# A change to a kernel

A Trainium2 kernel in Tile for eight cores. Each change is traced through the code before it is run; then its result is given, and at the end why.

## The inputs

From the reference program:

~~~python
kernel_name = 'mk_adj_resnorm_d4_adj_r2_c16883'
~~~

The reference program's inputs, by name, type and shape, before any split over the cores:

~~~text
x: bfloat16 [32, 256, 256]
adj: bfloat16 [32, 256, 256]
nodemask: bfloat16 [32, 256]
L0_gnn_W: bfloat16 [256, 512]
L1_gnn_W1: bfloat16 [512, 256]
L1_gnn_b1: bfloat16 [512]
L1_gnn_gamma: bfloat16 [512]
L1_gnn_beta: bfloat16 [512]
L1_gnn_W2: bfloat16 [256, 512]
L1_gnn_b2: bfloat16 [256]
L2_gnn_Wqk: bfloat16 [256, 512]
L2_gnn_Wv: bfloat16 [256, 256]
L3_gnn_Wv: bfloat16 [256, 256]
L3_gnn_bv: bfloat16 [256]
L3_gnn_aw: bfloat16 [512, 1]
L3_gnn_ab: bfloat16 [1]
L3_gnn_Wk: bfloat16 [3, 256, 256]
L3_gnn_bk: bfloat16 [3, 256]
~~~

## The kernel

This version passes the check below.

~~~python
import concourse.tile as tile
import concourse.bass as bass
from concourse import mybir
from concourse.libnrt import (
    PhysicalAddress,
    get_dma_mask_from_physical,
    logical_to_physical_core_id,
)
ACT = mybir.ActivationFunctionType
ALU = mybir.AluOpType
AX = mybir.AxisListType
ET = mybir.EngineType
BF = mybir.dt.bfloat16
F32 = mybir.dt.float32
NB = 4
LN_EPS = 1e-5
KEEP = ("AHT", "PT", "rows", "am", "x4")
def input_shard_spec():
    ax = ("core_a", "core_b", "hbm")
    return {"x": (ax, None, None), "adj": (ax, None, None), "nodemask": (ax, None)}
def kernel(tc, ins, outs):
    nc = tc.nc
    V, S, G, T, SP = nc.vector, nc.scalar, nc.gpsimd, nc.tensor, nc.sync
    out = outs[0]
    with (
        tc.sbuf_pool(name="w", bufs=1) as wp,
        tc.sbuf_pool(name="sb", bufs=1) as sb,
        tc.psum_pool(name="ps", bufs=8) as pp,
        nc.allow_non_contiguous_dma(reason="small parameter vectors"),
    ):
        lands = [wp.tile([128, 8, 2, 256], BF, name=f"land{b}") for b in range(NB)]
        body(tc, nc, V, S, G, T, SP, ins, out, wp, sb, pp, lands)
def body(tc, nc, V, S, G, T, SP, ins, out, wp, sb, pp, lands):
    def ps(shape=(128, 2, 256)):
        return pp.tile(list(shape), F32, name="ps", tag="ps")
    x2d = ins["x"][:, :, :].rearrange("b i f -> (b i) f")
    a2d = ins["adj"][:, :, :].rearrange("b i f -> (b i) f")
    aT = wp.tile([128, 2, NB * 256], BF, name="aT")
    xT = wp.tile([128, 2, NB * 256], BF, name="xT")
    SP.dma_start(out=aT[:], in_=a2d, transpose=True)
    an = wp.tile([128, NB, 2, 256], BF, name="an")
    xn = wp.tile([128, NB, 2, 256], BF, name="xn")
    S.dma_start(out=an[:].rearrange("p b c f -> p (b c) f"),
                in_=a2d.rearrange("(t p) f -> p t f", p=128))
    SP.dma_start(out=xT[:], in_=x2d, transpose=True)
    S.dma_start(out=xn[:].rearrange("p b c f -> p (b c) f"),
                in_=x2d.rearrange("(t p) f -> p t f", p=128))
    W0T = wp.tile([128, 4, 256], BF, name="W0T")
    SP.dma_start(out=W0T[:], in_=ins["L0_gnn_W"][:, :], transpose=True)
    W1T = wp.tile([128, 2, 512], BF, name="W1T")
    SP.dma_start(out=W1T[:], in_=ins["L1_gnn_W1"][:, :], transpose=True)
    W2T = wp.tile([128, 4, 256], BF, name="W2T")
    SP.dma_start(out=W2T[:], in_=ins["L1_gnn_W2"][:, :], transpose=True)
    WqkT = wp.tile([128, 4, 256], BF, name="WqkT")
    SP.dma_start(out=WqkT[:], in_=ins["L2_gnn_Wqk"][:, :], transpose=True)
    Wv3T = wp.tile([128, 2, 256], BF, name="Wv3T")
    SP.dma_start(out=Wv3T[:], in_=ins["L3_gnn_Wv"][:, :], transpose=True)
    Wv2 = wp.tile([128, 2, 256], BF, name="Wv2")
    G.dma_start(out=Wv2[:], in_=ins["L2_gnn_Wv"][:, :].rearrange("(c p) o -> p c o", p=128))
    Wk = wp.tile([128, 3, 2, 256], BF, name="Wk")
    G.dma_start(out=Wk[:].rearrange("p k c o -> p (k c) o"),
                in_=ins["L3_gnn_Wk"][:, :, :].rearrange("k (c p) o -> p (k c) o", p=128))
    b1 = wp.tile([1, 512], BF, name="b1")
    G.dma_start(out=b1[:], in_=ins["L1_gnn_b1"][:].unsqueeze(0))
    gam = wp.tile([128, 4], BF, name="gam")
    G.dma_start(out=gam[:], in_=ins["L1_gnn_gamma"][:].rearrange("(c p) -> p c", p=128))
    bet = wp.tile([128, 4], BF, name="bet")
    G.dma_start(out=bet[:], in_=ins["L1_gnn_beta"][:].rearrange("(c p) -> p c", p=128))
    rhs2 = wp.tile([2, 256], BF, name="rhs2")
    G.dma_start(out=rhs2[1:2, :], in_=ins["L1_gnn_b2"][:].unsqueeze(0))
    bk = wp.tile([1, 3, 256], BF, name="bk")
    G.dma_start(out=bk[:], in_=ins["L3_gnn_bk"][:, :].unsqueeze(0))
    aw = wp.tile([128, 4], BF, name="aw")
    G.dma_start(out=aw[:], in_=ins["L3_gnn_aw"][:, 0].rearrange("(c p) -> p c", p=128))
    bv = wp.tile([128, 2], BF, name="bv")
    G.dma_start(out=bv[:], in_=ins["L3_gnn_bv"][:].rearrange("(c p) -> p c", p=128))
    ab = wp.tile([128, 1], BF, name="ab")
    G.dma_start(out=ab[:], in_=ins["L3_gnn_ab"][:].unsqueeze(0).to_broadcast([128, 1]))
    mrow = wp.tile([128, NB, 256], BF, name="mrow")
    G.dma_start(out=mrow[:], in_=ins["nodemask"][:, :].unsqueeze(0).to_broadcast([128, NB, 256]))
    mcol = wp.tile([128, NB, 2], BF, name="mcol")
    G.dma_start(out=mcol[:].rearrange("p b c -> p (b c)"),
                in_=ins["nodemask"][:, :].rearrange("b (c p) -> p (b c)", p=128))
    ones = wp.tile([128, 128], BF, name="ones")
    V.memset(ones[:], 1.0)
    ident = wp.tile([128, 128], BF, name="ident")
    G.affine_select(out=ident[:], in_=ones[:], pattern=[[-1, 128]], compare_op=ALU.is_equal,
                    fill=0.0, base=0, channel_multiplier=1)
    mhalf = wp.tile([128, 2], F32, name="mhalf")
    V.memset(mhalf[:], -0.5)
    W2g = wp.tile([128, 4, 256], BF, name="W2g")
    for c in range(4):
        V.tensor_scalar(W2g[:, c, :], W2T[:, c, :], gam[:, c:c + 1], None, ALU.mult)
    pbw = ps((1, 256))
    for c in range(4):
        T.matmul(pbw[:], lhsT=bet[:, c:c + 1], rhs=W2T[:, c, :], start=c == 0, stop=c == 3)
    S.activation(rhs2[0:1, :], pbw[:], ACT.Copy)
    pC = ps()
    for fc in range(2):
        for d in range(2):
            T.matmul(pC[:, fc, :], lhsT=WqkT[:, d, fc * 128:(fc + 1) * 128], rhs=WqkT[:, 2 + d, :],
                     start=d == 0, stop=d == 1)
    Cm = wp.tile([128, 2, 256], BF, name="Cm")
    S.activation(Cm[:], pC[:], ACT.Copy, scale=1.0 / 16.0)
    pa = ps((128, 2, 2))
    for fc in range(2):
        for h in range(2):
            for oc in range(2):
                T.matmul(pa[:, fc, h:h + 1], lhsT=Wv3T[:, oc, fc * 128:(fc + 1) * 128],
                         rhs=aw[:, 2 * h + oc:2 * h + oc + 1], start=oc == 0, stop=oc == 1)
    a12 = wp.tile([128, 2, 2], BF, name="a12")
    V.tensor_copy(a12[:], pa[:])
    a2bc = wp.tile([128, 2, 128], BF, name="a2bc")
    for fc in range(2):
        V.tensor_copy(a2bc[:, fc, :], a12[:, fc, 1:2].to_broadcast([128, 128]))
    bvb = wp.tile([128, 2, 128], BF, name="bvb")
    for oc in range(2):
        V.tensor_copy(bvb[:, oc, :], bv[:, oc:oc + 1].to_broadcast([128, 128]))
    pc_ = ps((128, 1))
    for c in range(4):
        T.matmul(pc_[:], lhsT=bvb[:, c % 2, :], rhs=aw[:, c:c + 1], start=c == 0, stop=c == 3)
    ccol = wp.tile([128, 1], F32, name="ccol")
    V.tensor_tensor(ccol[:], pc_[:], ab[:], ALU.add)
    bks = wp.tile([1, 256], BF, name="bks")
    bk01 = wp.tile([1, 256], F32, name="bk01")
    V.tensor_tensor(bk01[:], bk[:, 0, :], bk[:, 1, :], ALU.add)
    V.tensor_tensor(bks[:], bk01[:], bk[:, 2, :], ALU.add)
    st = [dict() for _ in range(NB)]
    def t_(b, name, shape, dt=BF):
        bufs = 4 if name in KEEP else (2 if name in ("AH", "HT", "BH") else 3)
        return sb.tile(list(shape), dt, name=f"{name}_{b}", tag=name, bufs=bufs)
    def aTb(b, jc):
        return aT[:, jc, b * 256:(b + 1) * 256]
    def prep(b):
        d = st[b]
        HT = t_(b, "HT", (128, 2, 256))
        Be = t_(b, "Be", (128, 2), F32)
        for e in range(2):
            V.tensor_scalar(HT[:, e, :], aTb(b, e), 0.0, None, ALU.not_equal, ALU.add,
                            accum_out=Be[:, e:e + 1])
        pd = ps((128, 4))
        for c in range(2):
            for e in range(2):
                T.matmul(pd[:, c:c + 1], lhsT=aT[:, e, b * 256 + c * 128:b * 256 + (c + 1) * 128],
                         rhs=ones[:, 0:1], start=e == 0, stop=e == 1)
        for c in range(2):
            for e in range(2):
                T.matmul(pd[:, 2 + c:3 + c], lhsT=HT[:, e, c * 128:(c + 1) * 128],
                         rhs=aT[:, e, b * 256:b * 256 + 1], start=e == 0, stop=e == 1)
        dg = t_(b, "dg", (128, 4), F32)
        V.tensor_scalar(dg[:, 0:2], pd[:, 0:2], 1e-6, None, ALU.max)
        V.tensor_scalar(dg[:, 2:4], pd[:, 2:4], 1e-30, None, ALU.max)
        di = t_(b, "di", (128, 4), F32)
        V.reciprocal(di[:], dg[:])
        dn = t_(b, "dn", (128, 2), F32)
        V.scalar_tensor_tensor(dn[:], pd[:, 2:4], 0.0, di[:, 2:4], ALU.is_gt, ALU.mult)
        Bm = t_(b, "Bm", (128, 2), F32)
        V.tensor_scalar(Bm[:], Be[:], 1.0, None, ALU.max)
        Bi = t_(b, "Bi", (128, 2), F32)
        V.reciprocal(Bi[:], Bm[:])
        BH = t_(b, "BH", (128, 2, 256))
        for e in range(2):
            V.tensor_scalar(BH[:, e, :], HT[:, e, :], Bi[:, e:e + 1], None, ALU.mult)
        AH = t_(b, "AH", (128, 2, 2, 256))
        for c in range(2):
            V.tensor_scalar(AH[:, c, 0, :], an[:, b, c, :], di[:, c:c + 1], None, ALU.mult)
            V.tensor_scalar(AH[:, c, 1, :], an[:, b, c, :], 0.0, dn[:, c:c + 1],
                            ALU.not_equal, ALU.mult)
        AHT = t_(b, "AHT", (128, 2, 2, 2, 128))
        SP.dma_start(out=AHT[:].rearrange("p c t j i -> p (c t j) i"),
                     in_=AH[:].rearrange("p c t j -> p (c t j)"), transpose=True)
        d["AHT"] = AHT
        pP = ps()
        for c in range(2):
            for e in range(2):
                T.matmul(pP[:, c, :], lhsT=BH[:, e, c * 128:(c + 1) * 128], rhs=AHT[:, :, 1, e, :],
                         start=e == 0, stop=e == 1)
        PT = t_(b, "PT", (128, 2, 256))
        S.activation(PT[:], pP[:], ACT.Copy)
        d["PT"] = PT
        pr = ps((1, 256))
        for c in range(2):
            T.matmul(pr[:], lhsT=ones[:, 0:1], rhs=PT[:, c, :], start=c == 0, stop=c == 1)
        rows = t_(b, "rows", (2, 256))
        V.memset(rows[:], 1.0)
        S.activation(rows[0:1, :], pr[:], ACT.Copy)
        d["rows"] = rows
        am = t_(b, "am", (128, 2, 256))
        for j in range(2):
            V.scalar_tensor_tensor(am[:, j, :], aTb(b, j), mcol[:, b, j:j + 1], mrow[:, b, :],
                                   ALU.mult, ALU.mult)
        d["am"] = am
    def stats_norm(b, nm, t, dst, n=256):
        bs = t_(b, nm + "bs", (128, 2, 6), F32)
        mv = t_(b, nm + "mv", (128, 2, 2), F32)
        for c in range(2):
            V.bn_stats(bs[:, c, :], t[:, c, :])
        for c in range(2):
            V.bn_aggr(mv[:, c, :], bs[:, c, :])
        ve = t_(b, nm + "ve", (128, 2), F32)
        V.tensor_scalar(ve[:], mv[:, :, 1], LN_EPS, None, ALU.add)
        rs = t_(b, nm + "rs", (128, 2), F32)
        G.tensor_tensor(rs[:], ve[:], mhalf[:], ALU.pow)
        for c in range(2):
            V.tensor_scalar(dst[:, c, :], t[:, c, :], mv[:, c, 0:1], rs[:, c:c + 1],
                            ALU.subtract, ALU.mult)
    def L0(b):
        d = st[b]
        pA, pY = ps(), ps()
        for c in range(2):
            for k in range(2):
                lt = xT[:, k, b * 256 + c * 128:b * 256 + (c + 1) * 128]
                T.matmul(pY[:, c, :], lhsT=lt, rhs=W0T[:, 2 + k, :], start=k == 0, stop=k == 1)
        y = t_(b, "y", (128, 2, 256))
        S.activation(y[:], pY[:], ACT.Copy)
        for c in range(2):
            for k in range(2):
                lt = xT[:, k, b * 256 + c * 128:b * 256 + (c + 1) * 128]
                T.matmul(pA[:, c, :], lhsT=lt, rhs=W0T[:, k, :], start=k == 0, stop=False)
            for j in range(2):
                T.matmul(pA[:, c, :], lhsT=d["AHT"][:, c, 0, j, :], rhs=y[:, j, :],
                         start=False, stop=j == 1)
        t0 = t_(b, "t0", (128, 2, 256))
        V.scalar_tensor_tensor(t0[:], pA[:], 0.0, xn[:, b, :, :], ALU.max, ALU.add)
        x1 = t_(b, "x1", (128, 2, 256))
        stats_norm(b, "l0", t0, x1)
        d["x1"] = x1
    def L1(b):
        d = st[b]
        x1, PT = d["x1"], d["PT"]
        pU = ps()
        for f in range(2):
            for c in range(2):
                T.matmul(pU[:, f, :], lhsT=x1[:, c, f * 128:(f + 1) * 128], rhs=PT[:, c, :],
                         start=c == 0, stop=c == 1)
        uT = t_(b, "uT", (128, 2, 256))
        S.activation(uT[:], pU[:], ACT.Copy)
        r = t_(b, "r", (128, 2, 512))
        for c in range(2):
            pH = ps((128, 512))
            for f in range(2):
                T.matmul(pH[:], lhsT=uT[:, f, c * 128:(c + 1) * 128], rhs=W1T[:, f, :],
                         start=f == 0, stop=False)
            T.matmul(pH[:], lhsT=ones[0:1, :], rhs=b1[:], start=False, stop=True)
            S.activation(r[:, c, :], pH[:], ACT.Relu)
        hn = t_(b, "hn", (128, 2, 512))
        stats_norm(b, "l1a", r, hn, 512)
        ph = t_(b, "ph", (128, 4, 256))
        for q in range(2):
            pQ = ps()
            for hh in range(2):
                h = 2 * q + hh
                for c in range(2):
                    T.matmul(pQ[:, hh, :], lhsT=hn[:, c, h * 128:(h + 1) * 128], rhs=PT[:, c, :],
                             start=c == 0, stop=c == 1)
            S.activation(ph[:, 2 * q:2 * q + 2, :], pQ[:], ACT.Copy)
        pO = ps()
        for c in range(2):
            for h in range(4):
                T.matmul(pO[:, c, :], lhsT=ph[:, h, c * 128:(c + 1) * 128], rhs=W2g[:, h, :],
                         start=h == 0, stop=False)
            T.matmul(pO[:, c, :], lhsT=d["rows"][:, c * 128:(c + 1) * 128], rhs=rhs2[:],
                     start=False, stop=True)
        t1 = t_(b, "t1", (128, 2, 256))
        V.scalar_tensor_tensor(t1[:], x1[:], 2.0, pO[:], ALU.mult, ALU.add)
        x2 = t_(b, "x2", (128, 2, 256))
        stats_norm(b, "l1b", t1, x2)
        d["x2"] = x2
    def transp(b, src, nm):
        pT = ps()
        for f in range(2):
            for c in range(2):
                T.matmul(pT[:, f, c * 128:(c + 1) * 128], lhsT=src[:, c, f * 128:(f + 1) * 128],
                         rhs=ident[:], start=True, stop=True)
        dst = t_(b, nm, (128, 2, 256))
        S.activation(dst[:], pT[:], ACT.Copy)
        return dst
    def L2(b):
        d = st[b]
        x2, am = d["x2"], d["am"]
        x2T = transp(b, x2, "x2T")
        pG = ps()
        for f in range(2):
            for j in range(2):
                T.matmul(pG[:, f, :], lhsT=x2[:, j, f * 128:(f + 1) * 128], rhs=am[:, j, :],
                         start=j == 0, stop=j == 1)
        ag = t_(b, "ag", (128, 2, 256))
        S.activation(ag[:], pG[:], ACT.Copy)
        pZ = ps()
        for f in range(2):
            for k in range(2):
                T.matmul(pZ[:, f, :], lhsT=Cm[:, k, f * 128:(f + 1) * 128], rhs=x2T[:, k, :],
                         start=k == 0, stop=k == 1)
        pr = t_(b, "pr", (128, 2, 256))
        V.tensor_tensor(pr[:], pZ[:], ag[:], ALU.mult)
        pW = ps((128, 260))
        for f in range(2):
            T.matmul(pW[:, 0:256], lhsT=ones[:], rhs=pr[:, f, :], start=f == 0, stop=f == 1)
        for c in range(2):
            for f in range(2):
                T.matmul(pW[:, 256 + c:257 + c], lhsT=pr[:, f, c * 128:(c + 1) * 128],
                         rhs=ones[:, 0:1], start=f == 0, stop=f == 1)
        nm = t_(b, "nm", (128, 1), F32)
        V.tensor_reduce(nm[:], pW[:, 0:256], AX.X, ALU.max, negate=True)
        ej = t_(b, "ej", (128, 256))
        es = t_(b, "es", (128, 1), F32)
        S.activation(ej[:], pW[:, 0:256], ACT.Exp, bias=nm[:], accum_out=es[:])
        ec = t_(b, "ec", (128, 2), F32)
        S.activation(ec[:], pW[:, 256:258], ACT.Exp, bias=nm[:])
        ri = t_(b, "ri", (128, 1), F32)
        V.reciprocal(ri[:], es[:])
        p = t_(b, "p", (128, 2), F32)
        V.tensor_scalar(p[:], ec[:], ri[:], None, ALU.mult)
        pV = ps()
        for c in range(2):
            for k in range(2):
                T.matmul(pV[:, c, :], lhsT=x2T[:, k, c * 128:(c + 1) * 128], rhs=Wv2[:, k, :],
                         start=k == 0, stop=k == 1)
        t2 = t_(b, "t2", (128, 2, 256))
        for c in range(2):
            V.scalar_tensor_tensor(t2[:, c, :], pV[:, c, :], p[:, c:c + 1], x2[:, c, :],
                                   ALU.mult, ALU.add)
        x3 = t_(b, "x3", (128, 2, 256))
        stats_norm(b, "l2", t2, x3)
        d["x3"] = x3
    def L3(b):
        d = st[b]
        x3 = d["x3"]
        x3T = transp(b, x3, "x3T")
        pS = ps((128, 260))
        for k in range(2):
            T.matmul(pS[:, 0:256], lhsT=a2bc[:, k, :], rhs=x3T[:, k, :], start=k == 0, stop=k == 1)
        for j in range(2):
            for k in range(2):
                T.matmul(pS[:, 256 + j:257 + j], lhsT=x3T[:, k, j * 128:(j + 1) * 128],
                         rhs=a12[:, k, 0:1], start=k == 0, stop=k == 1)
        sj = t_(b, "sj", (128, 4), F32)
        V.tensor_scalar(sj[:, 0:2], pS[:, 256:258], ccol[:], None, ALU.add)
        V.tensor_scalar(sj[:, 2:4], pS[:, 256:258], ccol[:], 0.2, ALU.add, ALU.mult)
        E = t_(b, "E", (128, 2, 2, 256))
        for j in range(2):
            S.activation(E[:, 0, j, :], pS[:, 0:256], ACT.Exp, bias=sj[:, j:j + 1])
            S.activation(E[:, 1, j, :], pS[:, 0:256], ACT.Exp, bias=sj[:, 2 + j:3 + j], scale=0.2)
        Em = t_(b, "Em", (128, 2, 256))
        V.tensor_tensor(Em[:], E[:, 0, :, :], E[:, 1, :, :], ALU.max)
        al = t_(b, "al", (128, 2, 256))
        V.tensor_tensor(al[:], Em[:], aT[:, :, b * 256:(b + 1) * 256], ALU.mult)
        def xw(k, bias):
            p = ps()
            for c in range(2):
                for f in range(2):
                    T.matmul(p[:, c, :], lhsT=x3T[:, f, c * 128:(c + 1) * 128], rhs=Wk[:, k, f, :],
                             start=f == 0, stop=(f == 1 and not bias))
                if bias:
                    T.matmul(p[:, c, :], lhsT=ones[0:1, :], rhs=bks[:], start=False, stop=True)
            dst = t_(b, f"xw{k}", (128, 2, 256))
            S.activation(dst[:], p[:], ACT.Copy)
            return dst
        y2 = xw(2, False)
        B1 = xw(1, False)
        B0 = xw(0, True)
        pR = ps((128, 2))
        for c in range(2):
            for j in range(2):
                T.matmul(pR[:, c:c + 1], lhsT=al[:, j, c * 128:(c + 1) * 128], rhs=ones[:, 0:1],
                         start=j == 0, stop=j == 1)
        rr = t_(b, "rr", (128, 2), F32)
        V.tensor_scalar(rr[:], pR[:], 1e-12, None, ALU.add)
        ri = t_(b, "ri3", (128, 2), F32)
        V.reciprocal(ri[:], rr[:])
        def prop(src, base, nm, dt):
            p = ps()
            for c in range(2):
                for j in range(2):
                    T.matmul(p[:, c, :], lhsT=al[:, j, c * 128:(c + 1) * 128], rhs=src[:, j, :],
                             start=j == 0, stop=j == 1)
            dst = t_(b, nm, (128, 2, 256), dt)
            for c in range(2):
                V.scalar_tensor_tensor(dst[:, c, :], p[:, c, :], ri[:, c:c + 1], base[:, c, :],
                                       ALU.mult, ALU.add)
            return dst
        y1 = prop(y2, B1, "y1", BF)
        hh = prop(y1, B0, "hh", BF)
        t3 = t_(b, "t3", (128, 2, 256))
        V.scalar_tensor_tensor(t3[:], hh[:], 0.0, x3[:], ALU.max, ALU.add)
        x4 = t_(b, "x4", (128, 2, 256))
        stats_norm(b, "l3", t3, x4)
        d["x4"] = x4
    def send(b, tcc):
        x4 = st[b]["x4"]
        land = lands[b]
        for arm in tc.SwitchCoreId([ET.Pool, ET.SP], n=256):
            base = arm.logical - arm.logical % 8
            rank = arm.logical % 8
            phys = [logical_to_physical_core_id(base + r, arm.node_id_4, trn_type="TRN2")
                    for r in range(8)]
            masks = [get_dma_mask_from_physical(phys[r], phys[0]) for r in range(8)]
            if rank == 0:
                if b == 0:
                    tcc.wait_entry_barrier(synchronizes=[l[:] for l in lands])
                tcc.wait_inc(tcc.sems[b], sum(bin(m).count("1") for m in masks[1:]),
                             acquire=[land[:]])
                ov = out[:, :, :].rearrange("(r b) (c p) f -> b c p r f", b=NB, p=128)
                for c in range(2):
                    SP.dma_start(out=ov[b, c][:, 0:1, :], in_=x4[:, c:c + 1, :])
                    SP.dma_start(out=ov[b, c][:, 1:8, :], in_=land[:, 1:8, c, :])
            else:
                pa = PhysicalAddress.from_phys(phys[0], node_id=arm.node_id_4)
                tcc.remote_dma(land[:, rank, :, :], x4[:], remote_sem=tcc.sems[b],
                               pid=pa.pnc, routing_id=pa.rid, dma_engine_mask=masks[rank])
    for b in range(NB):
        prep(b)
    L0(0)
    L1(0)
    for l in lands:
        G.tensor_copy(l[:, 0, 0, 0:2], st[0]["x2"][:, 0, 0:2])
    with tc.collective(
        replica_groups=[list(range(8))],
        shared_outs=[l[:] for l in lands],
        sems=NB,
    ) as tcc:
        for b in range(NB):
            if b:
                L0(b)
                L1(b)
            L2(b)
            L3(b)
            send(b, tcc)
~~~

## The check

Each version is built for the chip and then run in the instruction-level simulator with its race detector on. The run must end, and the outputs must be finite and agree with the reference within bounds. A version can fail by a data race, a semaphore race, a deadlock, NaN or inf, wrong values, a read of memory that it has not written, or a refusal by the build. The simulator fills memory that was never written with NaN and refuses most reads of bytes that still belong to an earlier tile. Tile gives a tile its slot at its first write; tiles of one tag take their slots in the order in which the code first writes them, while other ready work may be reordered; a deadlock over slots is found when the kernel is built. The race detector takes semaphore waits and drains, with what follows from them, as order. Queue order serves between TensorE's matmuls and transposes, except in the row-tile case below; on another engine it does not order a compute instruction's write after an earlier compute instruction's read, whatever the distance. It also counts as data races, when nothing orders them, two engines on one PSUM bank and 32-partition quadrant, reads included; two matmuls from different row tiles of one tiling mode into one bank and quadrant; and two Pool instructions in which different Q7 cores both read or both write the same 16 partitions, the cores being counted from each operand's start partition. A wait on an engine's compute instruction covers its earlier compute instructions. Most reads of SBUF or PSUM bytes last written under another tensor's name are refused, padding included.

## Change 1, to the kernel above

~~~diff
--- before.py
+++ after.py
@@ -14,7 +14,6 @@
 F32 = mybir.dt.float32
 NB = 4
 LN_EPS = 1e-5
-KEEP = ("AHT", "PT", "rows", "am", "x4")
 def input_shard_spec():
     ax = ("core_a", "core_b", "hbm")
     return {"x": (ax, None, None), "adj": (ax, None, None), "nodemask": (ax, None)}
@@ -33,20 +32,41 @@
 def body(tc, nc, V, S, G, T, SP, ins, out, wp, sb, pp, lands):
     def ps(shape=(128, 2, 256)):
         return pp.tile(list(shape), F32, name="ps", tag="ps")
+    ones = wp.tile([128, 128], BF, name="ones")
+    V.memset(ones[:], 1.0)
+    ident = wp.tile([128, 128], BF, name="ident")
+    G.affine_select(out=ident[:], in_=ones[:], pattern=[[-1, 128]], compare_op=ALU.is_equal,
+                    fill=0.0, base=0, channel_multiplier=1)
+    mhalf = wp.tile([128, 2], F32, name="mhalf")
+    V.memset(mhalf[:], -0.5)
+    orow = wp.tile([1, 256], BF, name="orow")
+    V.memset(orow[:], 1.0)
+    zo3 = wp.tile([3, 1], F32, name="zo3")
+    V.memset(zo3[:], 1.0)
+    V.memset(zo3[0:2, :], 0.0)
+    e2 = wp.tile([1, 3], BF, name="e2")
+    V.memset(e2[:], 0.0)
+    V.memset(e2[:, 2:3], 1.0)
+    neg3 = wp.tile([128, 3], BF, name="neg3")
+    V.memset(neg3[:], 0.0)
+    V.memset(neg3[:, 1:2], -1.0)
+    betL = wp.tile([128, 4, 3], BF, name="betL")
+    V.memset(betL[:], 0.0)
     x2d = ins["x"][:, :, :].rearrange("b i f -> (b i) f")
     a2d = ins["adj"][:, :, :].rearrange("b i f -> (b i) f")
-    aT = wp.tile([128, 2, NB * 256], BF, name="aT")
-    xT = wp.tile([128, 2, NB * 256], BF, name="xT")
-    SP.dma_start(out=aT[:], in_=a2d, transpose=True)
-    an = wp.tile([128, NB, 2, 256], BF, name="an")
-    xn = wp.tile([128, NB, 2, 256], BF, name="xn")
-    S.dma_start(out=an[:].rearrange("p b c f -> p (b c) f"),
-                in_=a2d.rearrange("(t p) f -> p t f", p=128))
-    SP.dma_start(out=xT[:], in_=x2d, transpose=True)
-    S.dma_start(out=xn[:].rearrange("p b c f -> p (b c) f"),
-                in_=x2d.rearrange("(t p) f -> p t f", p=128))
+    aT = [wp.tile([128, 2, 512], BF, name=f"aT{h}") for h in range(2)]
+    xT = [wp.tile([128, 2, 512], BF, name=f"xT{h}") for h in range(2)]
+    an = [wp.tile([128, 4, 256], BF, name=f"an{h}") for h in range(2)]
+    xn = [wp.tile([128, 4, 256], BF, name=f"xn{h}") for h in range(2)]
     W0T = wp.tile([128, 4, 256], BF, name="W0T")
-    SP.dma_start(out=W0T[:], in_=ins["L0_gnn_W"][:, :], transpose=True)
+    for h in range(2):
+        r = slice(h * 512, (h + 1) * 512)
+        SP.dma_start(out=aT[h][:], in_=a2d[r, :], transpose=True)
+        S.dma_start(out=an[h][:], in_=a2d[r, :].rearrange("(t p) f -> p t f", p=128))
+        SP.dma_start(out=xT[h][:], in_=x2d[r, :], transpose=True)
+        if h == 0:
+            SP.dma_start(out=W0T[:], in_=ins["L0_gnn_W"][:, :], transpose=True)
+        S.dma_start(out=xn[h][:], in_=x2d[r, :].rearrange("(t p) f -> p t f", p=128))
     W1T = wp.tile([128, 2, 512], BF, name="W1T")
     SP.dma_start(out=W1T[:], in_=ins["L1_gnn_W1"][:, :], transpose=True)
     W2T = wp.tile([128, 4, 256], BF, name="W2T")
@@ -56,82 +76,59 @@
     Wv3T = wp.tile([128, 2, 256], BF, name="Wv3T")
     SP.dma_start(out=Wv3T[:], in_=ins["L3_gnn_Wv"][:, :], transpose=True)
     Wv2 = wp.tile([128, 2, 256], BF, name="Wv2")
-    G.dma_start(out=Wv2[:], in_=ins["L2_gnn_Wv"][:, :].rearrange("(c p) o -> p c o", p=128))
+    S.dma_start(out=Wv2[:], in_=ins["L2_gnn_Wv"][:, :].rearrange("(c p) o -> p c o", p=128))
     Wk = wp.tile([128, 3, 2, 256], BF, name="Wk")
-    G.dma_start(out=Wk[:].rearrange("p k c o -> p (k c) o"),
+    S.dma_start(out=Wk[:].rearrange("p k c o -> p (k c) o"),
                 in_=ins["L3_gnn_Wk"][:, :, :].rearrange("k (c p) o -> p (k c) o", p=128))
+    mrow = wp.tile([128, NB, 256], BF, name="mrow")
+    G.dma_start(out=mrow[:], in_=ins["nodemask"][:, :].unsqueeze(0).to_broadcast([128, NB, 256]))
     b1 = wp.tile([1, 512], BF, name="b1")
     G.dma_start(out=b1[:], in_=ins["L1_gnn_b1"][:].unsqueeze(0))
-    gam = wp.tile([128, 4], BF, name="gam")
-    G.dma_start(out=gam[:], in_=ins["L1_gnn_gamma"][:].rearrange("(c p) -> p c", p=128))
-    bet = wp.tile([128, 4], BF, name="bet")
-    G.dma_start(out=bet[:], in_=ins["L1_gnn_beta"][:].rearrange("(c p) -> p c", p=128))
-    rhs2 = wp.tile([2, 256], BF, name="rhs2")
-    G.dma_start(out=rhs2[1:2, :], in_=ins["L1_gnn_b2"][:].unsqueeze(0))
+    prow = wp.tile([1, 1792], BF, name="prow")
+    G.dma_start(out=prow[:, 0:512], in_=ins["L1_gnn_gamma"][:].unsqueeze(0))
+    G.dma_start(out=prow[:, 512:1024], in_=ins["L1_gnn_beta"][:].unsqueeze(0))
+    b2 = wp.tile([1, 256], BF, name="b2")
+    G.dma_start(out=b2[:], in_=ins["L1_gnn_b2"][:].unsqueeze(0))
+    G.dma_start(out=prow[:, 1024:1536], in_=ins["L3_gnn_aw"][:, 0].unsqueeze(0))
+    G.dma_start(out=prow[:, 1536:1792], in_=ins["L3_gnn_bv"][:].unsqueeze(0))
     bk = wp.tile([1, 3, 256], BF, name="bk")
     G.dma_start(out=bk[:], in_=ins["L3_gnn_bk"][:, :].unsqueeze(0))
-    aw = wp.tile([128, 4], BF, name="aw")
-    G.dma_start(out=aw[:], in_=ins["L3_gnn_aw"][:, 0].rearrange("(c p) -> p c", p=128))
-    bv = wp.tile([128, 2], BF, name="bv")
-    G.dma_start(out=bv[:], in_=ins["L3_gnn_bv"][:].rearrange("(c p) -> p c", p=128))
     ab = wp.tile([128, 1], BF, name="ab")
-    G.dma_start(out=ab[:], in_=ins["L3_gnn_ab"][:].unsqueeze(0).to_broadcast([128, 1]))
-    mrow = wp.tile([128, NB, 256], BF, name="mrow")
-    G.dma_start(out=mrow[:], in_=ins["nodemask"][:, :].unsqueeze(0).to_broadcast([128, NB, 256]))
-    mcol = wp.tile([128, NB, 2], BF, name="mcol")
-    G.dma_start(out=mcol[:].rearrange("p b c -> p (b c)"),
-                in_=ins["nodemask"][:, :].rearrange("b (c p) -> p (b c)", p=128))
-    ones = wp.tile([128, 128], BF, name="ones")
-    V.memset(ones[:], 1.0)
-    ident = wp.tile([128, 128], BF, name="ident")
-    G.affine_select(out=ident[:], in_=ones[:], pattern=[[-1, 128]], compare_op=ALU.is_equal,
-                    fill=0.0, base=0, channel_multiplier=1)
-    mhalf = wp.tile([128, 2], F32, name="mhalf")
-    V.memset(mhalf[:], -0.5)
-    W2g = wp.tile([128, 4, 256], BF, name="W2g")
-    for c in range(4):
-        V.tensor_scalar(W2g[:, c, :], W2T[:, c, :], gam[:, c:c + 1], None, ALU.mult)
-    pbw = ps((1, 256))
-    for c in range(4):
-        T.matmul(pbw[:], lhsT=bet[:, c:c + 1], rhs=W2T[:, c, :], start=c == 0, stop=c == 3)
-    S.activation(rhs2[0:1, :], pbw[:], ACT.Copy)
-    pC = ps()
-    for fc in range(2):
-        for d in range(2):
-            T.matmul(pC[:, fc, :], lhsT=WqkT[:, d, fc * 128:(fc + 1) * 128], rhs=WqkT[:, 2 + d, :],
-                     start=d == 0, stop=d == 1)
-    Cm = wp.tile([128, 2, 256], BF, name="Cm")
-    S.activation(Cm[:], pC[:], ACT.Copy, scale=1.0 / 16.0)
-    pa = ps((128, 2, 2))
-    for fc in range(2):
-        for h in range(2):
-            for oc in range(2):
-                T.matmul(pa[:, fc, h:h + 1], lhsT=Wv3T[:, oc, fc * 128:(fc + 1) * 128],
-                         rhs=aw[:, 2 * h + oc:2 * h + oc + 1], start=oc == 0, stop=oc == 1)
-    a12 = wp.tile([128, 2, 2], BF, name="a12")
-    V.tensor_copy(a12[:], pa[:])
-    a2bc = wp.tile([128, 2, 128], BF, name="a2bc")
-    for fc in range(2):
-        V.tensor_copy(a2bc[:, fc, :], a12[:, fc, 1:2].to_broadcast([128, 128]))
-    bvb = wp.tile([128, 2, 128], BF, name="bvb")
-    for oc in range(2):
-        V.tensor_copy(bvb[:, oc, :], bv[:, oc:oc + 1].to_broadcast([128, 128]))
-    pc_ = ps((128, 1))
-    for c in range(4):
-        T.matmul(pc_[:], lhsT=bvb[:, c % 2, :], rhs=aw[:, c:c + 1], start=c == 0, stop=c == 3)
-    ccol = wp.tile([128, 1], F32, name="ccol")
-    V.tensor_tensor(ccol[:], pc_[:], ab[:], ALU.add)
-    bks = wp.tile([1, 256], BF, name="bks")
-    bk01 = wp.tile([1, 256], F32, name="bk01")
-    V.tensor_tensor(bk01[:], bk[:, 0, :], bk[:, 1, :], ALU.add)
-    V.tensor_tensor(bks[:], bk01[:], bk[:, 2, :], ALU.add)
+    SP.dma_start(out=ab[:], in_=ins["L3_gnn_ab"][:].unsqueeze(0).to_broadcast([128, 1]))
     st = [dict() for _ in range(NB)]
-    def t_(b, name, shape, dt=BF):
-        bufs = 4 if name in KEEP else (2 if name in ("AH", "HT", "BH") else 3)
+    def t_(b, name, shape, dt=BF, bufs=None):
+        bufs = bufs or (4 if name in ("AT", "PT", "am", "x4") else 3)
         return sb.tile(list(shape), dt, name=f"{name}_{b}", tag=name, bufs=bufs)
     def aTb(b, jc):
-        return aT[:, jc, b * 256:(b + 1) * 256]
-    def prep(b):
+        o = (b % 2) * 256
+        return aT[b // 2][:, jc, o:o + 256]
+    def anb(b, c):
+        return an[b // 2][:, (b % 2) * 2 + c, :]
+    def xnb(b):
+        return xn[b // 2][:, (b % 2) * 2:(b % 2) * 2 + 2, :]
+    def prepA(b):
+        d = st[b]
+        pd = ps((128, 4))
+        for c in range(2):
+            for e in range(2):
+                T.matmul(pd[:, c:c + 1], lhsT=aTb(b, e)[:, c * 128:(c + 1) * 128],
+                         rhs=ones[:, 0:1], start=e == 0, stop=e == 1)
+        dg = t_(b, "dg", (128, 2), F32)
+        V.tensor_scalar(dg[:], pd[:, 0:2], 1e-6, None, ALU.max)
+        di = t_(b, "di", (128, 2), F32)
+        V.reciprocal(di[:], dg[:])
+        dd = t_(b, "dd", (128, 2, 128))
+        for c in range(2):
+            V.tensor_scalar(dd[:, c, :], ident[:], di[:, c:c + 1], None, ALU.mult)
+        pT = ps()
+        for j in range(2):
+            for c in range(2):
+                T.matmul(pT[:, j, c * 128:(c + 1) * 128], lhsT=anb(b, c)[:, j * 128:(j + 1) * 128],
+                         rhs=dd[:, c, :], start=True, stop=True)
+        AT = t_(b, "AT", (128, 2, 256))
+        S.activation(AT[:], pT[:], ACT.Copy)
+        d["AT"] = AT
+    def prepH(b):
         d = st[b]
         HT = t_(b, "HT", (128, 2, 256))
         Be = t_(b, "Be", (128, 2), F32)
@@ -141,89 +138,155 @@
         pd = ps((128, 4))
         for c in range(2):
             for e in range(2):
-                T.matmul(pd[:, c:c + 1], lhsT=aT[:, e, b * 256 + c * 128:b * 256 + (c + 1) * 128],
-                         rhs=ones[:, 0:1], start=e == 0, stop=e == 1)
-        for c in range(2):
-            for e in range(2):
-                T.matmul(pd[:, 2 + c:3 + c], lhsT=HT[:, e, c * 128:(c + 1) * 128],
-                         rhs=aT[:, e, b * 256:b * 256 + 1], start=e == 0, stop=e == 1)
-        dg = t_(b, "dg", (128, 4), F32)
-        V.tensor_scalar(dg[:, 0:2], pd[:, 0:2], 1e-6, None, ALU.max)
-        V.tensor_scalar(dg[:, 2:4], pd[:, 2:4], 1e-30, None, ALU.max)
-        di = t_(b, "di", (128, 4), F32)
-        V.reciprocal(di[:], dg[:])
-        dn = t_(b, "dn", (128, 2), F32)
-        V.scalar_tensor_tensor(dn[:], pd[:, 2:4], 0.0, di[:, 2:4], ALU.is_gt, ALU.mult)
+                T.matmul(pd[:, c:c + 1], lhsT=HT[:, e, c * 128:(c + 1) * 128],
+                         rhs=aTb(b, e)[:, 0:1], start=e == 0, stop=e == 1)
         Bm = t_(b, "Bm", (128, 2), F32)
         V.tensor_scalar(Bm[:], Be[:], 1.0, None, ALU.max)
         Bi = t_(b, "Bi", (128, 2), F32)
         V.reciprocal(Bi[:], Bm[:])
         BH = t_(b, "BH", (128, 2, 256))
-        for e in range(2):
-            V.tensor_scalar(BH[:, e, :], HT[:, e, :], Bi[:, e:e + 1], None, ALU.mult)
-        AH = t_(b, "AH", (128, 2, 2, 256))
-        for c in range(2):
-            V.tensor_scalar(AH[:, c, 0, :], an[:, b, c, :], di[:, c:c + 1], None, ALU.mult)
-            V.tensor_scalar(AH[:, c, 1, :], an[:, b, c, :], 0.0, dn[:, c:c + 1],
-                            ALU.not_equal, ALU.mult)
-        AHT = t_(b, "AHT", (128, 2, 2, 2, 128))
-        SP.dma_start(out=AHT[:].rearrange("p c t j i -> p (c t j) i"),
-                     in_=AH[:].rearrange("p c t j -> p (c t j)"), transpose=True)
-        d["AHT"] = AHT
+        G.tensor_tensor(BH[:], HT[:], Bi[:].unsqueeze(2).to_broadcast([128, 2, 256]), ALU.mult)
+        dg = t_(b, "dgn", (128, 2), F32)
+        V.tensor_scalar(dg[:], pd[:, 0:2], 1e-30, None, ALU.max)
+        di = t_(b, "din", (128, 2), F32)
+        V.reciprocal(di[:], dg[:])
+        dn = t_(b, "dn", (128, 2), F32)
+        V.scalar_tensor_tensor(dn[:], pd[:, 0:2], 0.0, di[:], ALU.is_gt, ALU.mult)
+        dd = t_(b, "ddn", (128, 2, 128))
+        for c in range(2):
+            V.tensor_scalar(dd[:, c, :], ident[:], dn[:, c:c + 1], None, ALU.mult)
+        pG = ps()
+        for c in range(2):
+            for e in range(2):
+                T.matmul(pG[:, c, :], lhsT=HT[:, e, c * 128:(c + 1) * 128], rhs=BH[:, e, :],
+                         start=e == 0, stop=e == 1)
+        Gm = t_(b, "Gm", (128, 2, 256))
+        S.activation(Gm[:], pG[:], ACT.Copy)
         pP = ps()
-        for c in range(2):
-            for e in range(2):
-                T.matmul(pP[:, c, :], lhsT=BH[:, e, c * 128:(c + 1) * 128], rhs=AHT[:, :, 1, e, :],
-                         start=e == 0, stop=e == 1)
+        for k in range(2):
+            for c in range(2):
+                T.matmul(pP[:, k, c * 128:(c + 1) * 128], lhsT=Gm[:, c, k * 128:(k + 1) * 128],
+                         rhs=dd[:, c, :], start=True, stop=True)
         PT = t_(b, "PT", (128, 2, 256))
         S.activation(PT[:], pP[:], ACT.Copy)
         d["PT"] = PT
-        pr = ps((1, 256))
-        for c in range(2):
-            T.matmul(pr[:], lhsT=ones[:, 0:1], rhs=PT[:, c, :], start=c == 0, stop=c == 1)
-        rows = t_(b, "rows", (2, 256))
-        V.memset(rows[:], 1.0)
-        S.activation(rows[0:1, :], pr[:], ACT.Copy)
-        d["rows"] = rows
+    def prepM(b):
+        d = st[b]
+        pm = ps((128, 2))
+        for c in range(2):
+            T.matmul(pm[:, c:c + 1], lhsT=mrow[0:1, b, c * 128:(c + 1) * 128], rhs=ones[0:1, 0:1],
+                     start=True, stop=True)
+        mc = t_(b, "mc", (128, 2))
+        V.tensor_copy(mc[:], pm[:])
+        a1 = t_(b, "am1", (128, 2, 256))
+        o = (b % 2) * 256
+        G.tensor_tensor(a1[:], aT[b // 2][:, :, o:o + 256],
+                        mrow[:, b, :].unsqueeze(1).to_broadcast([128, 2, 256]), ALU.mult)
         am = t_(b, "am", (128, 2, 256))
-        for j in range(2):
-            V.scalar_tensor_tensor(am[:, j, :], aTb(b, j), mcol[:, b, j:j + 1], mrow[:, b, :],
-                                   ALU.mult, ALU.mult)
+        G.tensor_tensor(am[:], a1[:], mc[:].unsqueeze(2).to_broadcast([128, 2, 256]), ALU.mult)
         d["am"] = am
-    def stats_norm(b, nm, t, dst, n=256):
+    W = {}
+    def wprep1():
+        pc = ps((128, 14))
+        for c in range(14):
+            T.matmul(pc[:, c:c + 1], lhsT=prow[:, c * 128:(c + 1) * 128], rhs=ones[0:1, 0:1],
+                     start=True, stop=True)
+        pcol = wp.tile([128, 14], BF, name="pcol")
+        V.tensor_copy(pcol[:], pc[:])
+        W["pcol"] = pcol
+        V.tensor_copy(betL[:, :, 0], pcol[:, 4:8])
+        W2g = wp.tile([128, 4, 256], BF, name="W2g")
+        for c in range(4):
+            V.tensor_scalar(W2g[:, c, :], W2T[:, c, :], pcol[:, c:c + 1], None, ALU.mult)
+        W["W2g"] = W2g
+        pb = ps((3, 256))
+        for c in range(4):
+            T.matmul(pb[:], lhsT=betL[:, c, :], rhs=W2T[:, c, :], start=c == 0, stop=False)
+        for c in range(4):
+            T.matmul(pb[:], lhsT=neg3[:], rhs=W2g[:, c, :], start=False, stop=False)
+        T.matmul(pb[:], lhsT=e2[:], rhs=b2[:], start=False, stop=True)
+        rhs3 = wp.tile([3, 256], BF, name="rhs3")
+        S.activation(rhs3[:], pb[:], ACT.Copy)
+        W["rhs3"] = rhs3
+    def wprep2():
+        pC = ps()
+        for fc in range(2):
+            for d in range(2):
+                T.matmul(pC[:, fc, :], lhsT=WqkT[:, d, fc * 128:(fc + 1) * 128],
+                         rhs=WqkT[:, 2 + d, :], start=d == 0, stop=d == 1)
+        Cm = wp.tile([128, 2, 256], BF, name="Cm")
+        S.activation(Cm[:], pC[:], ACT.Copy, scale=1.0 / 16.0)
+        W["Cm"] = Cm
+    def wprep3():
+        pcol = W["pcol"]
+        pa = ps((128, 2, 2))
+        for fc in range(2):
+            for h in range(2):
+                for oc in range(2):
+                    T.matmul(pa[:, fc, h:h + 1], lhsT=Wv3T[:, oc, fc * 128:(fc + 1) * 128],
+                             rhs=pcol[:, 8 + 2 * h + oc:9 + 2 * h + oc], start=oc == 0, stop=oc == 1)
+        a12 = wp.tile([128, 2, 2], BF, name="a12")
+        V.tensor_copy(a12[:], pa[:])
+        a1bc = wp.tile([128, 2, 128], BF, name="a1bc")
+        for fc in range(2):
+            V.tensor_copy(a1bc[:, fc, :], a12[:, fc, 0:1].to_broadcast([128, 128]))
+        bvb = wp.tile([128, 2, 128], BF, name="bvb")
+        for oc in range(2):
+            V.tensor_copy(bvb[:, oc, :], pcol[:, 12 + oc:13 + oc].to_broadcast([128, 128]))
+        pc_ = ps((128, 1))
+        for c in range(4):
+            T.matmul(pc_[:], lhsT=bvb[:, c % 2, :], rhs=pcol[:, 8 + c:9 + c], start=c == 0, stop=c == 3)
+        ccol = wp.tile([128, 1], F32, name="ccol")
+        V.tensor_tensor(ccol[:], pc_[:], ab[:], ALU.add)
+        bk01 = wp.tile([1, 256], F32, name="bk01")
+        G.tensor_tensor(bk01[:], bk[:, 0, :], bk[:, 1, :], ALU.add)
+        bks = wp.tile([1, 256], BF, name="bks")
+        G.tensor_tensor(bks[:], bk01[:], bk[:, 2, :], ALU.add)
+        W["a12"], W["a1bc"], W["ccol"], W["bks"] = a12, a1bc, ccol, bks
+    def lnstats(b, nm, t, n=256):
         bs = t_(b, nm + "bs", (128, 2, 6), F32)
         mv = t_(b, nm + "mv", (128, 2, 2), F32)
         for c in range(2):
             V.bn_stats(bs[:, c, :], t[:, c, :])
-        for c in range(2):
             V.bn_aggr(mv[:, c, :], bs[:, c, :])
         ve = t_(b, nm + "ve", (128, 2), F32)
         V.tensor_scalar(ve[:], mv[:, :, 1], LN_EPS, None, ALU.add)
         rs = t_(b, nm + "rs", (128, 2), F32)
         G.tensor_tensor(rs[:], ve[:], mhalf[:], ALU.pow)
-        for c in range(2):
-            V.tensor_scalar(dst[:, c, :], t[:, c, :], mv[:, c, 0:1], rs[:, c:c + 1],
-                            ALU.subtract, ALU.mult)
+        return mv, rs
+    def norm(b, nm, t, dst, pool=False):
+        mv, rs = lnstats(b, nm, t)
+        if pool:
+            ng = t_(b, nm + "ng", (128, 2), F32)
+            G.tensor_scalar(ng[:], mv[:, :, 0], -1.0, None, ALU.mult)
+        for c in range(2):
+            if pool:
+                G.tensor_scalar(dst[:, c, :], t[:, c, :], ng[:, c:c + 1], rs[:, c:c + 1],
+                                ALU.add, ALU.mult)
+            else:
+                V.tensor_scalar(dst[:, c, :], t[:, c, :], mv[:, c, 0:1], rs[:, c:c + 1],
+                                ALU.subtract, ALU.mult)
     def L0(b):
         d = st[b]
+        o = (b % 2) * 256
+        def xt(k, c):
+            return xT[b // 2][:, k, o + c * 128:o + (c + 1) * 128]
         pA, pY = ps(), ps()
         for c in range(2):
             for k in range(2):
-                lt = xT[:, k, b * 256 + c * 128:b * 256 + (c + 1) * 128]
-                T.matmul(pY[:, c, :], lhsT=lt, rhs=W0T[:, 2 + k, :], start=k == 0, stop=k == 1)
+                T.matmul(pY[:, c, :], lhsT=xt(k, c), rhs=W0T[:, 2 + k, :], start=k == 0, stop=k == 1)
         y = t_(b, "y", (128, 2, 256))
         S.activation(y[:], pY[:], ACT.Copy)
         for c in range(2):
             for k in range(2):
-                lt = xT[:, k, b * 256 + c * 128:b * 256 + (c + 1) * 128]
-                T.matmul(pA[:, c, :], lhsT=lt, rhs=W0T[:, k, :], start=k == 0, stop=False)
+                T.matmul(pA[:, c, :], lhsT=xt(k, c), rhs=W0T[:, k, :], start=k == 0, stop=False)
             for j in range(2):
-                T.matmul(pA[:, c, :], lhsT=d["AHT"][:, c, 0, j, :], rhs=y[:, j, :],
+                T.matmul(pA[:, c, :], lhsT=d["AT"][:, j, c * 128:(c + 1) * 128], rhs=y[:, j, :],
                          start=False, stop=j == 1)
         t0 = t_(b, "t0", (128, 2, 256))
-        V.scalar_tensor_tensor(t0[:], pA[:], 0.0, xn[:, b, :, :], ALU.max, ALU.add)
+        V.scalar_tensor_tensor(t0[:], pA[:], 0.0, xnb(b), ALU.max, ALU.add)
         x1 = t_(b, "x1", (128, 2, 256))
-        stats_norm(b, "l0", t0, x1)
+        norm(b, "l0", t0, x1)
         d["x1"] = x1
     def L1(b):
         d = st[b]
@@ -241,30 +304,41 @@
             for f in range(2):
                 T.matmul(pH[:], lhsT=uT[:, f, c * 128:(c + 1) * 128], rhs=W1T[:, f, :],
                          start=f == 0, stop=False)
-            T.matmul(pH[:], lhsT=ones[0:1, :], rhs=b1[:], start=False, stop=True)
+            T.matmul(pH[:], lhsT=orow[:, 0:128], rhs=b1[:], start=False, stop=True)
             S.activation(r[:, c, :], pH[:], ACT.Relu)
-        hn = t_(b, "hn", (128, 2, 512))
-        stats_norm(b, "l1a", r, hn, 512)
+        mv, rs = lnstats(b, "l1a", r)
+        PS = t_(b, "PS", (128, 2, 256))
+        for c in range(2):
+            V.tensor_scalar(PS[:, c, :], PT[:, c, :], rs[:, c:c + 1], None, ALU.mult)
+        mr = t_(b, "mr", (128, 2, 3))
+        V.memset(mr[:], 1.0)
+        V.memset(mr[:, :, 2:3], 0.0)
+        V.tensor_tensor(mr[:, :, 1], mv[:, :, 0], rs[:], ALU.mult)
+        pr = ps((3, 256))
+        for c in range(2):
+            T.matmul(pr[:], lhsT=mr[:, c, :], rhs=PT[:, c, :], start=c == 0, stop=c == 1)
+        rows = t_(b, "rows", (3, 256))
+        S.activation(rows[:], pr[:], ACT.Identity, bias=zo3[:])
         ph = t_(b, "ph", (128, 4, 256))
         for q in range(2):
             pQ = ps()
             for hh in range(2):
                 h = 2 * q + hh
                 for c in range(2):
-                    T.matmul(pQ[:, hh, :], lhsT=hn[:, c, h * 128:(h + 1) * 128], rhs=PT[:, c, :],
+                    T.matmul(pQ[:, hh, :], lhsT=r[:, c, h * 128:(h + 1) * 128], rhs=PS[:, c, :],
                              start=c == 0, stop=c == 1)
             S.activation(ph[:, 2 * q:2 * q + 2, :], pQ[:], ACT.Copy)
         pO = ps()
         for c in range(2):
             for h in range(4):
-                T.matmul(pO[:, c, :], lhsT=ph[:, h, c * 128:(c + 1) * 128], rhs=W2g[:, h, :],
+                T.matmul(pO[:, c, :], lhsT=ph[:, h, c * 128:(c + 1) * 128], rhs=W["W2g"][:, h, :],
                          start=h == 0, stop=False)
-            T.matmul(pO[:, c, :], lhsT=d["rows"][:, c * 128:(c + 1) * 128], rhs=rhs2[:],
+            T.matmul(pO[:, c, :], lhsT=rows[:, c * 128:(c + 1) * 128], rhs=W["rhs3"][:],
                      start=False, stop=True)
         t1 = t_(b, "t1", (128, 2, 256))
         V.scalar_tensor_tensor(t1[:], x1[:], 2.0, pO[:], ALU.mult, ALU.add)
         x2 = t_(b, "x2", (128, 2, 256))
-        stats_norm(b, "l1b", t1, x2)
+        norm(b, "l1b", t1, x2)
         d["x2"] = x2
     def transp(b, src, nm):
         pT = ps()
@@ -277,7 +351,7 @@
         return dst
     def L2(b):
         d = st[b]
-        x2, am = d["x2"], d["am"]
+        x2, am, Cm = d["x2"], d["am"], W["Cm"]
         x2T = transp(b, x2, "x2T")
         pG = ps()
         for f in range(2):
@@ -321,72 +395,82 @@
             V.scalar_tensor_tensor(t2[:, c, :], pV[:, c, :], p[:, c:c + 1], x2[:, c, :],
                                    ALU.mult, ALU.add)
         x3 = t_(b, "x3", (128, 2, 256))
-        stats_norm(b, "l2", t2, x3)
+        norm(b, "l2", t2, x3)
         d["x3"] = x3
     def L3(b):
         d = st[b]
         x3 = d["x3"]
+        a12, a1bc, ccol, bks = W["a12"], W["a1bc"], W["ccol"], W["bks"]
         x3T = transp(b, x3, "x3T")
         pS = ps((128, 260))
         for k in range(2):
-            T.matmul(pS[:, 0:256], lhsT=a2bc[:, k, :], rhs=x3T[:, k, :], start=k == 0, stop=k == 1)
-        for j in range(2):
+            T.matmul(pS[:, 0:256], lhsT=a1bc[:, k, :], rhs=x3T[:, k, :], start=k == 0, stop=k == 1)
+        for c in range(2):
             for k in range(2):
-                T.matmul(pS[:, 256 + j:257 + j], lhsT=x3T[:, k, j * 128:(j + 1) * 128],
-                         rhs=a12[:, k, 0:1], start=k == 0, stop=k == 1)
+                T.matmul(pS[:, 256 + c:257 + c], lhsT=x3T[:, k, c * 128:(c + 1) * 128],
+                         rhs=a12[:, k, 1:2], start=k == 0, stop=k == 1)
         sj = t_(b, "sj", (128, 4), F32)
         V.tensor_scalar(sj[:, 0:2], pS[:, 256:258], ccol[:], None, ALU.add)
         V.tensor_scalar(sj[:, 2:4], pS[:, 256:258], ccol[:], 0.2, ALU.add, ALU.mult)
-        E = t_(b, "E", (128, 2, 2, 256))
-        for j in range(2):
-            S.activation(E[:, 0, j, :], pS[:, 0:256], ACT.Exp, bias=sj[:, j:j + 1])
-            S.activation(E[:, 1, j, :], pS[:, 0:256], ACT.Exp, bias=sj[:, 2 + j:3 + j], scale=0.2)
+        E = t_(b, "E", (128, 2, 2, 256), bufs=3)
+        for c in range(2):
+            S.activation(E[:, 0, c, :], pS[:, 0:256], ACT.Exp, bias=sj[:, c:c + 1])
+            S.activation(E[:, 1, c, :], pS[:, 0:256], ACT.Exp, bias=sj[:, 2 + c:3 + c], scale=0.2)
         Em = t_(b, "Em", (128, 2, 256))
         V.tensor_tensor(Em[:], E[:, 0, :, :], E[:, 1, :, :], ALU.max)
         al = t_(b, "al", (128, 2, 256))
-        V.tensor_tensor(al[:], Em[:], aT[:, :, b * 256:(b + 1) * 256], ALU.mult)
-        def xw(k, bias):
+        rs = t_(b, "ars", (128, 2), F32)
+        for c in range(2):
+            V.scalar_tensor_tensor(al[:, c, :], Em[:, c, :], 1.0, anb(b, c), ALU.mult, ALU.mult,
+                                   accum_out=rs[:, c:c + 1])
+        rr = t_(b, "rr", (128, 2), F32)
+        V.tensor_scalar(rr[:], rs[:], 1e-12, None, ALU.add)
+        ri = t_(b, "ri3", (128, 2), F32)
+        V.reciprocal(ri[:], rr[:])
+        dr = t_(b, "dr", (128, 2, 128))
+        for c in range(2):
+            V.tensor_scalar(dr[:, c, :], ident[:], ri[:, c:c + 1], None, ALU.mult)
+        pL = ps()
+        for j in range(2):
+            for c in range(2):
+                T.matmul(pL[:, j, c * 128:(c + 1) * 128], lhsT=al[:, c, j * 128:(j + 1) * 128],
+                         rhs=dr[:, c, :], start=True, stop=True)
+        aN = t_(b, "aN", (128, 2, 256))
+        S.activation(aN[:], pL[:], ACT.Copy)
+        def xw(k, prev):
             p = ps()
             for c in range(2):
                 for f in range(2):
                     T.matmul(p[:, c, :], lhsT=x3T[:, f, c * 128:(c + 1) * 128], rhs=Wk[:, k, f, :],
-                             start=f == 0, stop=(f == 1 and not bias))
-                if bias:
-                    T.matmul(p[:, c, :], lhsT=ones[0:1, :], rhs=bks[:], start=False, stop=True)
+                             start=f == 0, stop=(f == 1 and prev is None))
+                if k == 0:
+                    T.matmul(p[:, c, :], lhsT=orow[:, 0:128], rhs=bks[:], start=False, stop=False)
+                if prev is not None:
+                    for j in range(2):
+                        T.matmul(p[:, c, :], lhsT=aN[:, j, c * 128:(c + 1) * 128], rhs=prev[:, j, :],
+                                 start=False, stop=j == 1)
+            if k == 0:
+                return p
             dst = t_(b, f"xw{k}", (128, 2, 256))
             S.activation(dst[:], p[:], ACT.Copy)
             return dst
-        y2 = xw(2, False)
-        B1 = xw(1, False)
-        B0 = xw(0, True)
-        pR = ps((128, 2))
-        for c in range(2):
-            for j in range(2):
-                T.matmul(pR[:, c:c + 1], lhsT=al[:, j, c * 128:(c + 1) * 128], rhs=ones[:, 0:1],
-                         start=j == 0, stop=j == 1)
-        rr = t_(b, "rr", (128, 2), F32)
-        V.tensor_scalar(rr[:], pR[:], 1e-12, None, ALU.add)
-        ri = t_(b, "ri3", (128, 2), F32)
-        V.reciprocal(ri[:], rr[:])
-        def prop(src, base, nm, dt):
-            p = ps()
-            for c in range(2):
-                for j in range(2):
-                    T.matmul(p[:, c, :], lhsT=al[:, j, c * 128:(c + 1) * 128], rhs=src[:, j, :],
-                             start=j == 0, stop=j == 1)
-            dst = t_(b, nm, (128, 2, 256), dt)
-            for c in range(2):
-                V.scalar_tensor_tensor(dst[:, c, :], p[:, c, :], ri[:, c:c + 1], base[:, c, :],
-                                       ALU.mult, ALU.add)
-            return dst
-        y1 = prop(y2, B1, "y1", BF)
-        hh = prop(y1, B0, "hh", BF)
+        y2 = xw(2, None)
+        y1 = xw(1, y2)
+        ph = xw(0, y1)
         t3 = t_(b, "t3", (128, 2, 256))
-        V.scalar_tensor_tensor(t3[:], hh[:], 0.0, x3[:], ALU.max, ALU.add)
+        V.scalar_tensor_tensor(t3[:], ph[:], 0.0, x3[:], ALU.max, ALU.add)
         x4 = t_(b, "x4", (128, 2, 256))
-        stats_norm(b, "l3", t3, x4)
+        norm(b, "l3", t3, x4)
         d["x4"] = x4
-    def send(b, tcc):
+    def early(b, tcc):
+        land = lands[b]
+        inc = tcc.remote_dma_broadcast_einops(land[:], st[b]["x4"][:], remote_sem=tcc.sems[b],
+                                              repeat="R p c f -> S p R c f")
+        tcc.wait_inc(tcc.sems[b], 16, acquire=[land[:]])
+        ov = out[:, :, :].rearrange("(r b) (c p) f -> b c p r f", b=NB, p=128)
+        for c in range(2):
+            SP.dma_start(out=ov[b, c], in_=land[:, :, c, :])
+    def final(b, tcc):
         x4 = st[b]["x4"]
         land = lands[b]
         for arm in tc.SwitchCoreId([ET.Pool, ET.SP], n=256):
@@ -396,8 +480,6 @@
                     for r in range(8)]
             masks = [get_dma_mask_from_physical(phys[r], phys[0]) for r in range(8)]
             if rank == 0:
-                if b == 0:
-                    tcc.wait_entry_barrier(synchronizes=[l[:] for l in lands])
                 tcc.wait_inc(tcc.sems[b], sum(bin(m).count("1") for m in masks[1:]),
                              acquire=[land[:]])
                 ov = out[:, :, :].rearrange("(r b) (c p) f -> b c p r f", b=NB, p=128)
@@ -408,12 +490,17 @@
                 pa = PhysicalAddress.from_phys(phys[0], node_id=arm.node_id_4)
                 tcc.remote_dma(land[:, rank, :, :], x4[:], remote_sem=tcc.sems[b],
                                pid=pa.pnc, routing_id=pa.rid, dma_engine_mask=masks[rank])
+    prepA(0)
+    L0(0)
+    prepH(0)
+    wprep1()
+    wprep2()
+    wprep3()
+    for b in range(1, NB):
+        prepA(b)
+        prepH(b)
     for b in range(NB):
-        prep(b)
-    L0(0)
-    L1(0)
-    for l in lands:
-        G.tensor_copy(l[:, 0, 0, 0:2], st[0]["x2"][:, 0, 0:2])
+        prepM(b)
     with tc.collective(
         replica_groups=[list(range(8))],
         shared_outs=[l[:] for l in lands],
@@ -422,7 +509,9 @@
         for b in range(NB):
             if b:
                 L0(b)
-                L1(b)
+            L1(b)
             L2(b)
             L3(b)
-            send(b, tcc)
+            if b < NB - 1:
+                early(b, tcc)
+        final(NB - 1, tcc)
~~~

### Trace

1. Hunks in order.
   - `KEEP` goes.
   - Constants move first; `orow`, `zo3`, `e2`, `neg3` and `betL` are new.
   - `aT`, `xT`, `an` and `xn` split into halves of 512 rows. `Wv2` and `Wk` loads move to the ACT queue, `ab` to SP. Parameter vectors land in `prow` [1,1792].
   - `prep` becomes `prepA`, `prepH` and `prepM`; the SBUF transpose DMA is replaced by matmuls against scaled identities.
   - `wprep1`, `wprep2` and `wprep3` fill `W`.
   - `stats_norm` splits into `lnstats` and `norm`.
   - L1 folds its inner normalisation into `PS` and three-row `rows`/`rhs3`.
   - L3 puts i on partitions and accumulates the propagation in PSUM.
   - `send` becomes `early` (b = 0..2, a broadcast) and `final` (b = 3). The explicit entry wait and the four Pool writes into `lands` go.

2. Constants. `zo3` is set to 1 and rows 0:2 to 0, giving (0,0,1). `e2` is (0,0,1), `neg3` is (0,-1,0) per partition. All start at partition 0, are written whole before use, and are ordered by tile dependencies. Closed.

3. Half loads. For b = 3, `aTb` picks `aT[1]` with o = 256; `anb(3,1)` picks `an[1][:, 3, :]`, rows 896..1023; `xnb(3)` takes slots 2:4. These match `"(t p) f -> p t f"`. Does moving `Wv2`, `Wk` and `ab` off Pool need a cast? The Trainium skill ties casting DMAs to SWDGE. The tiles are bf16, and the sibling weights go through uncast SP transposes, so one input dtype makes these plain copies. No transposes are added on the ACT queue.

4. `prepA`. `pd[:, c]` sums adj[i,j] over j. `lhsT=anb(b, c)[:, j block]` with `rhs=dd[:, c, :]` gives adj[i,j]·di[i] at partition j, column i. L0 uses `d["AT"][:, j, c*128:...]` as lhsT, so j is contracted. Each block is a complete start/stop matmul; clearing bits in the bank leaves earlier blocks' data in place. Correct.

5. `prepH`. `Gm[i,j]` = Σe HT[e,i]·BH[e,j]; multiplying by diag(dn) puts Gm[i,j]·dn[i] at [j,i], the old PT. Pool's `BH` product reads SBUF only and starts at partition 0. `pd` is read through `dn` before `pG` is needed, and `dn` waits on nothing later, so no PSUM slot cycle arises there.

6. `prepM`. A K=1 matmul turns `mrow[0:1, b, ...]` into a column; `am` is aT × row × column, as before. Pool operands are `aT`, `mrow`, `mc` and `a1`, all SBUF; `pm` is read by VectorE alone.

7. `wprep1`. 1792/128 = 14 columns: gamma 0:4, beta 4:8, aw 8:12, bv 12:14. `pb` row 0 is beta·W2, row 1 is −Σ W2g, row 2 is b2. It is one group: start on the first matmul, stop on the `e2` one. In `wprep3`, `8 + 2 * h + oc` stays within 8..11, and `12 + oc` within 12..13. Closed.

8. L1. r·(rs·PT) − (Σ mean·rs·PT)·1 equals the normalised product, and `W2g` restores gamma. `rows` holds ΣPT, Σ mean·rs·PT, and 0+1, pairing with `rhs3`. Signs agree. bf16 rounding of these rows is of ordinary size.

9. L3. Formerly partition j held a1·x_j and the free index held a2·x_i. Now the free axis uses `a1bc` and the partition column uses `a12[:, k, 1:2]`, so the same score sits at [i,j] and is masked by `anb`. `accum_out` is fp32 and must sum over j; the call names no reduce operation, and the Trainium skill does not say which applies. The usual accumulator is an add. `pL` then transposes and scales by ri. `xw` keeps each c group contiguous: Wk matmuls, `bks` for k = 0, then the `aN` matmuls with stop at j == 1. `ph` is the sole PSUM input of the t3 instruction. Correct.

10. Slots. Most tags have three buffers and four trips. Trip 3's `x1` takes trip 0's slot, whose last readers are in L1(0). `AT`, `PT`, `am` and `x4` have four. About 23 one-KiB tags × 3, four × 4, three 2-KiB tags × 3 and roughly 70 KiB of `wp` come to under 190 KiB of about 208. Closed.

11. Removed entry items. Are the lands readable on rank 0? For b < 3, `early` broadcasts from every core, and output reads `land[:, :, c, :]`. For b = 3, rank 0 reads slots 1:8, filled by the other seven. `wait_entry_barrier` was called only by the rank that sends nothing; now every rank sends in `early(0)` first. Whether the builder waits there is not printed, so nothing is concluded.

12. The semaphore of `early`. `inc = tcc.remote_dma_broadcast_einops(...)` returns a count that is then unused, while the wait reads `tcc.wait_inc(tcc.sems[b], 16, acquire=[land[:]])`. Is 16 the full count? The pattern has eight senders R, each filling one of eight slots on each receiver. By the Trainium skill's DMA page, participating engines each post one strongly ordered increment, and only the full count means landed. `final` counts accordingly: it sums the bits of every sender's mask.

13. Two readings. If each sender reaches a receiver through two engines, 8 × 2 = 16 and the wait is exact. If each sender's copy uses all 16 engines, the receiver gets 8 × 16 = 128, and 16 is one sender's worth. `x4` is 128 partitions, which the DMA page spreads over 16 engines. In that case the wait can be met by any mixture of senders' increments while seven slots are still arriving, and `SP.dma_start(out=ov[b, c], in_=land[:, :, c, :])` follows it. The engine allotment of the broadcast is not printed, so this cannot be settled outright. The discarded return value is the only printed expression of the true total.

14. `final`. Semaphore 3 is used once; its wait is the mask sum over ranks 1..7, as before. Rank 0 writes its own `x4` to row 0 and the rest from `land`. Closed.

15. Weighing. The arithmetic, slots and layouts close. The exposed place is the constant 16 for eight senders. A shortfall would first appear as a wait that different increments can satisfy, on every core at b = 0, before any value comparison. The outcome where the broadcast gives two engines per destination remains open and would pass. The forecast leans to the semaphore race.

Verdict before the run: it fails with a semaphore race (chance of passing: 42 in 100).

### Result

The version passed the check.

## Why change 1 passed

A near version was refused by the build:

~~~text
ValueError: Not enough space for pool "sb" with 145.5 kb per partition, max_allocated=0 in MemoryType.SB. There was 131.0625 kb per partition left
Pool allocated at kernel.py:33
~~~

From that version to this one:

~~~diff
--- before.py
+++ after.py
@@ -97,5 +97,6 @@
     SP.dma_start(out=ab[:], in_=ins["L3_gnn_ab"][:].unsqueeze(0).to_broadcast([128, 1]))
     st = [dict() for _ in range(NB)]
-    def t_(b, name, shape, dt=BF, bufs=4):
+    def t_(b, name, shape, dt=BF, bufs=None):
+        bufs = bufs or (4 if name in ("AT", "PT", "am", "x4") else 3)
         return sb.tile(list(shape), dt, name=f"{name}_{b}", tag=name, bufs=bufs)
     def aTb(b, jc):
~~~

The tightest place is space in the pool `sb`. The deciding rule comes from the message: the pool must fit in what earlier pools leave.

In the near version `t_` defaulted to `bufs=4`, and the build asked for 145.5 kb with 131.0625 kb left. The printed shapes reproduce that figure. The tags hold 27 tiles of 1 KiB, three of 2 KiB, five of 512 bytes and 1.375 KiB of small tiles padded to 32 bytes, or 36.875 KiB for one buffer each. Four of each, with `E` fixed at `bufs=3`, make 145.5 KiB.

The passing line `bufs or (4 if name in ("AT", "PT", "am", "x4") else 3)` gives 114.625 KiB, which fits. Its exceptions include `PT` and `am`: in code order, trip 0's tiles of those tags are first read in L1 and L2, after the prep loops have written all four. Whether three buffers would do for them is not shown: a fourth write would wait for trip 0's readers, and other ready work may be reordered ahead of it.

The wait `tcc.wait_inc(tcc.sems[b], 16, acquire=[land[:]])` is also right. By the settled facts about the tools, a `repeat=` broadcast is a push in which each sender adds 2 on every receiver, and `lands` are SBUF tiles: 8 × 2 = 16.

On a chip. No chip run of this version is shown, and a pass in the simulator leaves that open.

The trace in hindsight. Steps 13 and 15 went wrong over `tcc.wait_inc(tcc.sems[b], 16, acquire=[land[:]])`. Step 13 named the true reading, "8 × 2 = 16", yet it also carried the engine spread of an ordinary DMA over to the broadcast, and step 15 leaned to that reading. For eight senders, 16 divides evenly, and a push adds 2 per sender. The call itself executes nothing by default: it declares a count, and this core's later accesses to `land`, here the output DMAs, wait for it.

Step 10 closed space loosely. `wp` comes to about 77 KiB rather than "roughly 70 KiB", the five 512-byte tags and the small tiles were left out, and the total is about 191.4 KiB, not "under 190". The conclusion held, but the `bufs` default that decides it was not quoted. Step 11 left the removed `wait_entry_barrier` open; the passing run reported no race there.

To carry over. When a change rewrites many tags and sets a default buffer count, sum the tags in bytes at that count. Count a broadcast's increments by the call's own rule (here 2 per sender for `repeat=` into SBUF), not by an ordinary DMA's engine spread.
